# A change to a kernel

A Trainium2 kernel in raw Bass. Each change is traced through the code before it is run; then its result is given, and at the end why.

## The inputs

From the reference program:

~~~python
kernel_name = 'mk_conv_seq_d1_conv_nchw192_8aa788'
_drawn_inputs = setup_inputs
def setup_inputs(seed: int = 0):
    np.random.seed(seed)
    _w = jnp.asarray
    def _rec_inputs():
        import jax
        import jax.numpy as jnp
        _gk = jax.random.key(seed)
        x = -0.0001538 + 1 * jax.random.normal(jax.random.fold_in(_gk, 1), (8, 192, 64, 64), jnp.float32)
        return x
    x = _rec_inputs()
    def _L0_conv_setup():
        import jax, jax.numpy as jnp
        import numpy as np
        LATENT = 96
        RDK = LATENT ** 0.5
        key = jax.random.key(seed)
        k1, k2, k3, k4, k5 = jax.random.split(key, 5)
        B, C, H, W = (8, 192, 64, 64)
        x = jax.random.normal(k1, (B, C, H, W), dtype=jnp.float32)
        Wt = jax.random.normal(k2, (3 * LATENT, C), dtype=jnp.float32) * 0.05
        bt = jax.random.normal(k3, (3 * LATENT,), dtype=jnp.float32) * 0.05
        Wd = jax.random.normal(k4, (C, LATENT), dtype=jnp.float32) * 0.05
        bd = jax.random.normal(k5, (C,), dtype=jnp.float32) * 0.05
        return {'x': x, 'Wt': Wt, 'bt': bt, 'Wd': Wd, 'bd': bd}
    _L0_conv_all = _L0_conv_setup()
    _L0_conv_in = {k: v for k, v in _L0_conv_all.items() if k in ('Wt', 'bt', 'Wd', 'bd', )}
    del _L0_conv_all
    return {
        "x": x,
        "L0_conv_Wt": _L0_conv_in["Wt"],
        "L0_conv_bt": _L0_conv_in["bt"],
        "L0_conv_Wd": _L0_conv_in["Wd"],
        "L0_conv_bd": _L0_conv_in["bd"],
    }
def setup_inputs(seed=0):
    import zlib
    import numpy as np
    out = dict(_drawn_inputs(seed))
    spreads = {}
    factors = {'L0_conv_Wt': 4.226}
    for name, (base, spread) in spreads.items():
        noise = np.random.default_rng([zlib.crc32(name.encode()), seed]).standard_normal(out[name].shape)
        drawn = base * np.exp(spread * noise) if base else spread * noise
        out[name] = jnp.asarray(drawn.astype(out[name].dtype))
    for name, factor in factors.items():
        out[name] = (out[name] * factor).astype(out[name].dtype)
    return out
~~~

## The kernel

This version passes the check below.

~~~python
from contextlib import ExitStack
import concourse.bass as bass
from concourse import mybir
F32 = mybir.dt.float32
F32R = mybir.dt.float32r
ALU = mybir.AluOpType
ACT = mybir.ActivationFunctionType
AX = mybir.AxisListType
def attention_conv_kernel(nc, x, wt, bt, wd, out):
    B, C, N = x.shape
    L = wd.shape[0] - 1
    W3 = 3 * L
    P = 128
    R = C - P
    HALVES = 2
    CH = C // HALVES
    CHUNK = 512
    CHUNKS = N // CHUNK
    QT = N // P
    KT = CHUNK // P
    QB = N // CHUNK
    MAXES = KT * QB
    VG = 4
    MADE = 3 * QB
    SCALE = float(L) ** -0.5
    RING = 4
    LAG = 2
    STAGES = 4
    XRING = 4
    INVERT_SLOT = 6
    PROJECT_SLOT = [16, 19]
    MAX_IN_SLOT = [[n for n in range(MAXES) if 1 + n * 26 // MAXES == t] for t in range(QT)]
    LAST_PROJECT_SLOT = [16, 18]
    LAST_MAX_IN_SLOT = [[t - 6] if t >= 6 else [] for t in range(QT)]
    TILES = [(kind, i) for i in range(QB - 1) for kind in "kqv"]
    TILES = TILES[:-1] + [("q", QB - 1), ("k", QB - 1), ("v", QB - 2), ("v", QB - 1)]
    TILE_SLOTS = {("k", 0): 3}
    for i in range(QB - 1):
        TILE_SLOTS.setdefault(("k", i), 4 * i + {4: 4, 5: 3}.get(i, 2))
        TILE_SLOTS["q", i] = 4 * i + (5 if i == 4 else 4)
        TILE_SLOTS["v", i] = 4 * i + (6 if i in (3, 4) else 5)
    del TILE_SLOTS["v", QB - 2]
    TILE_IN_SLOT = {t: TILES.index(tile) for tile, t in TILE_SLOTS.items()}
    SPLIT_IN_SLOT = {max(0, 4 * i - 2) + part: (i, part) for i in range(QB) for part in range(2)}
    IN_SLOTS = len(TILE_IN_SLOT)
    Q_LAST = TILES.index(("q", QB - 1))
    TILE_BANK = []
    for u in range(len(TILES)):
        TILE_BANK.append(0 if u == 0 or TILES[u] == ("v", 3) else 1 - TILE_BANK[-1])
    BEFORE_PROJECT = TILES.index(("k", 3))
    AFTER_PROJECT = TILES.index(("k", 4))
    def tile_before(u):
        return max([w + 1 for w in range(u) if TILE_BANK[w] == TILE_BANK[u]], default=0)
    def tiles_of(i):
        return max(u for u, (_, w) in enumerate(TILES) if w == i) + 1
    def last_q(n):
        return TILES.index(("q", n // KT)) + 1
    FIRST_LEFT = QT - 6
    TAIL = [("tile", IN_SLOTS), ("pv", QT - 2), ("max", FIRST_LEFT), ("max", FIRST_LEFT + 1),
            ("max", MAXES - 4), ("max", MAXES - 3), ("tile", IN_SLOTS + 1), ("max", MAXES - 2), ("max", MAXES - 1),
            ("pv", QT - 1), ("tile", IN_SLOTS + 2), ("tile", IN_SLOTS + 3)]
    START = []
    for u, (kind, i) in enumerate(TILES[:IN_SLOTS]):
        START.append(("tile", u))
        if u > 1 and kind != "q":
            START += [("max", n) for n in (range(KT * i, KT * i + 2) if kind == "v" else range(KT * i - 2, KT * i))]
    START += [("max", n) for n in range(KT * (QB - 2), FIRST_LEFT)]
    START += [e for e in TAIL if e[0] != "pv"]
    START_DVE = []
    for e in START:
        if e[0] == "max" and START_DVE and START_DVE[-1][0] == "tile":
            held = START_DVE.pop()
            START_DVE += [e, held]
        elif e[0] == "max" and len(START_DVE) > 1 and START_DVE[-2][0] == "max":
            START_DVE.insert(-1, e)
        else:
            START_DVE.append(e)
    y_view = out.rearrange("b (h c) n -> b c h n", h=HALVES)
    x_view = x.rearrange("b (h c) n -> b c h n", h=HALVES)
    ctx = ExitStack()
    with ctx:
        def sb(name, shape, dt=F32):
            return ctx.enter_context(nc.sbuf_tensor(name, shape, dt))
        def bank(name):
            return ctx.enter_context(nc.psum_tensor(name, [P, CHUNK], F32))
        def sem(name):
            return ctx.enter_context(nc.semaphore(name))
        x_stage = sb("x_stage", [P, STAGES, 2, CHUNK])
        x_hi = sb("x_hi", [P, XRING, 2, CHUNK], F32R)
        x_lo = sb("x_lo", [P, XRING, 2, CHUNK], F32R)
        wa_in = sb("wa_in", [P, W3])
        wa_hi = sb("wa_hi", [P, W3], F32R)
        wa_lo = sb("wa_lo", [P, W3], F32R)
        wb_mix = sb("wb_mix", [P, W3], F32R)
        wb_bias = sb("wb_bias", [R + 2, W3], F32R)
        bias_lo = sb("bias_lo", [R + 2, W3], F32R)
        wd_hi = sb("wd_hi", [L + 1, C], F32R)
        wd_lo = sb("wd_lo", [L + 1, C], F32R)
        q_hi = sb("q_hi", [L + 1, N], F32R)
        q_lo = sb("q_lo", [L, N], F32R)
        k_hi = sb("k_hi", [L + 1, N], F32R)
        k_lo = sb("k_lo", [L, N], F32R)
        v_hi = sb("v_hi", [P, QT, L + 2], F32R)
        v_lo = sb("v_lo", [P, QT, L + 2], F32R)
        k_max = sb("k_max", [L, KT, P], F32R)
        part_max = sb("part_max", [P, KT, QB])
        neg_max = sb("neg_max", [P, KT], F32R)
        p_hi = sb("p_hi", [P, RING, CHUNK], F32R)
        p_lo = sb("p_lo", [P, RING, CHUNK], F32R)
        acc_sb = sb("acc_sb", [L + 1, CHUNK])
        sums = sb("sums", [P, KT])
        inverse = sb("inverse", [P, KT])
        inverse_row = sb("inverse_row", [1, CHUNK])
        inverse_all = sb("inverse_all", [P, CHUNK])
        att = sb("att", [L + 1, CHUNK])
        att_hi = sb("att_hi", [L + 1, CHUNK], F32R)
        att_lo = sb("att_lo", [L + 1, CHUNK], F32R)
        x_res = sb("x_res", [CH, HALVES, CHUNK])
        y_sb = sb("y_sb", [CH, HALVES, CHUNK])
        wb_in = x_stage[:, STAGES - 2, 1, 0:W3]
        bias_in = x_stage[R:R + 2, STAGES - 1, 0, 0:W3]
        wd_in = x_stage[0:L + 1, STAGES - 1, 1, 0:C]
        s_bank = [bank(f"s_bank{i}") for i in range(RING)]
        m_bank = [bank(f"m_bank{i}") for i in range(2)]
        y_bank = bank("y_bank")
        acc_bank = bank("acc_bank")
        tile_banks = [s_bank[RING - 1], y_bank]
        def s_of(t, making):
            return s_bank[t % (RING - 1 if making else RING)][:, :]
        weights_in = sem("weights_in")
        w_hi_done = sem("w_hi_done")
        w_lo_done = sem("w_lo_done")
        bias_moved = sem("bias_moved")
        ones_set = sem("ones_set")
        x_in = [sem(f"x_in{i}") for i in range(STAGES)]
        x_hi_done = sem("x_hi_done")
        x_lo_done = sem("x_lo_done")
        made = sem("made")
        hi_done = sem("hi_done")
        lo_done = sem("lo_done")
        k_copied = sem("k_copied")
        max_made = sem("max_made")
        max_taken = sem("max_taken")
        neg_max_done = sem("neg_max_done")
        max_row_in = sem("max_row_in")
        s_made = sem("s_made")
        p_hi_done = sem("p_hi_done")
        p_done = sem("p_done")
        p_lo_done = sem("p_lo_done")
        pv_done = sem("pv_done")
        acc_out = sem("acc_out")
        sums_in = sem("sums_in")
        inverse_done = sem("inverse_done")
        inverse_row_in = sem("inverse_row_in")
        inverse_spread = sem("inverse_spread")
        att_done = sem("att_done")
        y_made = sem("y_made")
        x_res_in = sem("x_res_in")
        y_done = sem("y_done")
        y_out = sem("y_out")
        def cols(j):
            return bass.ds(j * CHUNK, CHUNK)
        def is_zero(v):
            return isinstance(v, int) and v == 0
        def walk(eng, start, chunk):
            start()
            chunk(0, 0, 0, first=True)
            with eng.Fori(0, B - 1) as b:
                c = b * CHUNKS
                with eng.Fori(1, CHUNKS - 1) as j:
                    chunk(c + j, b, j)
                chunk(c + CHUNKS - 1, b, CHUNKS - 1, making=True)
                chunk(c + CHUNKS, b + 1, 0, first=True)
            c = (B - 1) * CHUNKS
            with eng.Fori(1, CHUNKS - 1) as j:
                chunk(c + j, B - 1, j)
            chunk(c + CHUNKS - 1, B - 1, CHUNKS - 1, final=True)
        def load_x(eng, b, j):
            stage = j % STAGES
            for dst, c0, c1, part in ((slice(0, R), P, C, 1), (slice(R, P), P, C, 1), (slice(0, P), 0, P, 0)):
                eng.dma_start(x_stage[dst, stage, part, :], x[b, c0:c1, cols(j)]).then_inc(x_in[stage], 16)
        block = ctx.enter_context(nc.Block())
        @block.sync
        def _(sp):
            def y_stored(c):
                sp.wait_ge(y_out, 16 * (c + 1))
            def move_max_row(c, j, stored=None):
                sp.wait_ge(neg_max_done, c + 1)
                if stored is not None:
                    y_stored(stored)
                row = k_hi[L:L + 1, cols(j)].rearrange("o (p t) -> o p t", t=KT)
                sp.dma_start(row.bitcast(F32), neg_max[:, :].bitcast(F32)).then_inc(max_row_in, 16)
            def finish(c, b, j):
                sp.dma_start(x_res[:, :, :], x_view[b, :, :, cols(j)]).then_inc(x_res_in, 16)
                sp.wait_ge(acc_out, c + 1)
                sp.dma_start(sums[:, :], acc_sb[0:1, :].rearrange("o (p t) -> o p t", t=KT)).then_inc(sums_in, 16)
                sp.wait_ge(inverse_done, c + 1)
                sp.dma_start(inverse_row[0:1, :].rearrange("o (p t) -> o p t", t=KT), inverse[:, :])\
                    .then_inc(inverse_row_in, 16)
                sp.wait_ge(inverse_row_in, 16 * (c + 1))
                sp.dma_start(inverse_all[:, :], inverse_row[0:1, None, :].to_broadcast([1, P, CHUNK]))\
                    .then_inc(inverse_spread, 16)
                sp.wait_ge(y_done, HALVES * (c + 1))
                sp.dma_start(y_view[b, :, :, cols(j)], y_sb[:, :, :]).then_inc(y_out, 16)
            def start():
                move_max_row(0, 0)
            def chunk(c, b, j, first=False, making=False, final=False):
                if making:
                    sp.wait_ge(made, MADE * (b + 1))
                    for i in range(2):
                        load_x(sp, b + 1, i)
                if not first:
                    finish(c - 1, b, j - 1)
                elif not is_zero(c):
                    finish(c - 1, b - 1, CHUNKS - 1)
                if final:
                    y_stored(c - 1)
                else:
                    move_max_row(c + 1, 0 if making else j + 1, None if is_zero(c) else c - 1)
            for src, dst in ((wt[0:P, :], wa_in[:, :]), (wt[P:C, :], wb_in[0:R, :]), (wt[P:C, :], wb_in[R:P, :]),
                             (bt.to_broadcast([2, W3]), bias_in), (wd, wd_in)):
                sp.dma_start(dst, src).then_inc(weights_in, 16)
            for j in range(2):
                load_x(sp, 0, j)
            sp.wait_ge(w_lo_done, 4)
            sp.dma_start(wb_bias[R + 1:R + 2, :].bitcast(F32), bias_lo[R:R + 1, :].bitcast(F32)).then_inc(bias_moved, 16)
            walk(sp, start, chunk)
            finish(B * CHUNKS - 1, B - 1, CHUNKS - 1)
            y_stored(B * CHUNKS - 1)
        @block.gpsimd
        def _(pool):
            def split_x(b, j):
                for part, rows in ((0, P), (1, R)):
                    pool.wait_ge(x_hi_done, 2 * (QB * b + j) + part + 1)
                    nc.gpsimd.tensor_tensor(x_lo[0:rows, j % XRING, part, :], x_stage[0:rows, j % STAGES, part, :],
                                            x_hi[0:rows, j % XRING, part, :], ALU.subtract).then_inc(x_lo_done, 1)
            def finish(c):
                pool.wait_ge(inverse_spread, 16 * (c + 1))
                for dst in (att, att_hi):
                    nc.gpsimd.tensor_tensor(dst[:, :], acc_sb[:, :], inverse_all[0:L + 1, :], ALU.mult)\
                        .then_inc(att_done, 1)
                pool.wait_ge(att_done, 3 * c + 2)
                nc.gpsimd.tensor_tensor(att_lo[:, :], att[:, :], att_hi[:, :], ALU.subtract).then_inc(att_done, 1)
            def start():
                for j in range(QB):
                    split_x(0, j)
            def chunk(c, b, j, first=False, making=False, final=False):
                if making:
                    for i in range(3):
                        split_x(b + 1, i)
                if not is_zero(c):
                    finish(c - 1)
                if making:
                    for i in range(3, QB):
                        split_x(b + 1, i)
            nc.gpsimd.memset(v_hi[:, :, 0:1].bitcast(F32), 1.0).then_inc(ones_set, 1)
            nc.gpsimd.memset(v_lo[:, :, 0:1].bitcast(F32), 0.0).then_inc(ones_set, 1)
            walk(pool, start, chunk)
            finish(B * CHUNKS - 1)
        @block.tensor
        def _(pe):
            def max_product(c, n):
                if n == 0:
                    pe.wait_ge(k_copied, c + 1)
                if n >= 2:
                    pe.wait_ge(max_taken, MAXES * c + n - 1)
                kt, qb = n % KT, n // KT
                nc.tensor.matmul(m_bank[n % 2][:, :], k_max[:, kt, :], q_hi[0:L, qb * CHUNK:(qb + 1) * CHUNK],
                                 start=True, stop=True).then_inc(max_made, 1)
            def max_product_made(b, n):
                if n % KT == 0:
                    pe.wait_ge(hi_done, MADE * b + last_q(n))
                max_product(CHUNKS * b, n)
            def make_tile(b, u, c=None):
                kind, i = TILES[u]
                if tile_before(u):
                    pe.wait_ge(lo_done, MADE * b + tile_before(u))
                if u == AFTER_PROJECT and c is not None:
                    pe.wait_ge(y_done, HALVES * c)
                pe.wait_ge(x_lo_done, 2 * (QB * b + i + 1))
                r = i % XRING
                dst = tile_banks[TILE_BANK[u]]
                if kind == "v":
                    s = slice(L, 2 * L)
                    for t in range(VG):
                        q = slice(t * P, (t + 1) * P)
                        o = dst[:, t * L:(t + 1) * L]
                        nc.tensor.matmul(o, x_stage[:, i % STAGES, 0, q], wa_in[:, s], start=True, stop=False)
                        nc.tensor.matmul(o, x_hi[:, r, 1, q], wb_mix[:, s], start=False, stop=False)
                        last = nc.tensor.matmul(o, x_lo[0:R + 2, r, 1, q], wb_bias[:, s], start=False, stop=True)
                else:
                    s = slice(0, L) if kind == "q" else slice(2 * L, 3 * L)
                    o = dst[0:L, :]
                    nc.tensor.matmul(o, wa_hi[:, s], x_hi[:, r, 0, :], start=True, stop=False)
                    nc.tensor.matmul(o, wa_lo[:, s], x_hi[:, r, 0, :], start=False, stop=False)
                    nc.tensor.matmul(o, wa_hi[:, s], x_lo[:, r, 0, :], start=False, stop=False)
                    nc.tensor.matmul(o, wb_mix[:, s], x_hi[:, r, 1, :], start=False, stop=False)
                    last = nc.tensor.matmul(o, wb_bias[:, s], x_lo[0:R + 2, r, 1, :], start=False, stop=True)
                last.then_inc(made, 1)
            def start():
                for what, n in START:
                    if what == "tile":
                        make_tile(0, n)
                    else:
                        max_product_made(0, n)
            def add_pv(c, t):
                pe.wait_ge(p_lo_done, QT * c + t + 1)
                for i, (v, p) in enumerate(((v_hi, p_hi), (v_lo, p_hi), (v_hi, p_lo))):
                    last = nc.tensor.matmul(acc_bank[0:L + 1, :], v[:, t, 0:L + 1], p[:, t % RING, :],
                                            start=(t == 0 and i == 0), stop=(t == QT - 1 and i == 2))
                last.then_inc(pv_done, 1)
            def project(c, h):
                if h == 0:
                    pe.wait_ge(att_done, 3 * (c + 1))
                else:
                    pe.wait_ge(y_done, HALVES * c + h)
                s = slice(h * CH, (h + 1) * CH)
                nc.tensor.matmul(y_bank[0:CH, :], wd_hi[:, s], att_hi[:, :], start=True, stop=False)
                nc.tensor.matmul(y_bank[0:CH, :], wd_lo[:, s], att_hi[:, :], start=False, stop=False)
                nc.tensor.matmul(y_bank[0:CH, :], wd_hi[:, s], att_lo[:, :], start=False, stop=True)\
                    .then_inc(y_made, 1)
            def chunk(c, b, j, first=False, making=False, final=False):
                pe.wait_ge(max_row_in, 16 * (c + 1))
                if first:
                    pe.wait_ge(lo_done, MADE * b + Q_LAST + 1)
                projects = LAST_PROJECT_SLOT if making else PROJECT_SLOT
                for t in range(QT):
                    if first and t == RING - 1:
                        pe.wait_ge(lo_done, MADE * (b + 1))
                    q = slice(t * P, (t + 1) * P)
                    dst = s_of(t, making)
                    nc.tensor.matmul(dst, q_hi[:, q], k_hi[:, cols(j)], start=True, stop=False)
                    nc.tensor.matmul(dst, q_hi[0:L, q], k_lo[:, cols(j)], start=False, stop=False)
                    nc.tensor.matmul(dst, q_lo[:, q], k_hi[0:L, cols(j)], start=False, stop=True).then_inc(s_made, 1)
                    if not making and not final:
                        for n in MAX_IN_SLOT[t]:
                            max_product(c + 1, n)
                    if t in projects and not is_zero(c):
                        if making and t == projects[0]:
                            pe.wait_ge(lo_done, MADE * (b + 1) + BEFORE_PROJECT + 1)
                        project(c - 1, projects.index(t))
                    if t == LAG and not is_zero(c):
                        pe.wait_ge(acc_out, c)
                    if t >= LAG:
                        add_pv(c, t - LAG)
                    elif t == 0 and not first:
                        for w in range(QT - LAG, QT):
                            add_pv(c - 1, w)
                    if making:
                        for n in LAST_MAX_IN_SLOT[t]:
                            max_product_made(b + 1, n)
                        if t in TILE_IN_SLOT:
                            make_tile(b + 1, TILE_IN_SLOT[t], c)
                if making:
                    for what, n in TAIL:
                        if what == "tile":
                            make_tile(b + 1, n)
                        elif what == "pv":
                            add_pv(c, n)
                        else:
                            max_product_made(b + 1, n)
                elif final:
                    for t in range(QT - LAG, QT):
                        add_pv(c, t)
            pe.wait_ge(w_lo_done, 4)
            pe.wait_ge(w_hi_done, 4)
            pe.wait_ge(bias_moved, 16)
            pe.wait_ge(ones_set, 4)
            walk(pe, start, chunk)
            for h in range(HALVES):
                project(B * CHUNKS - 1, h)
        @block.scalar
        def _(act):
            def split_x(b, j, part):
                if part == 0:
                    load_next(b, j)
                nc.scalar.activation(x_hi[:, j % XRING, part, :], x_stage[:, j % STAGES, part, :], ACT.Copy)\
                    .then_inc(x_hi_done, 1)
            def load_next(b, j):
                if j >= XRING:
                    act.wait_ge(made, MADE * b + tiles_of(j - XRING))
                if 1 <= j < QB - 1:
                    if j + 1 >= STAGES:
                        act.wait_ge(made, MADE * b + tiles_of(j + 1 - STAGES))
                        act.wait_ge(x_lo_done, 2 * (QB * b + j + 2 - STAGES))
                    elif is_zero(b):
                        act.wait_ge(w_lo_done, 4)
                    load_x(act, b, j + 1)
                act.wait_ge(x_in[j % STAGES], 48 * (QB // STAGES * b + j // STAGES + 1))
            def copy_k(c, j):
                src = k_hi[0:L, cols(j)].rearrange("l (p t) -> l t p", t=KT)
                nc.scalar.activation(k_max[:, :, :], src, ACT.Copy).then_inc(k_copied, 1)
            def store_acc(c):
                act.wait_ge(pv_done, QT * (c + 1))
                nc.scalar.activation(acc_sb[:, :], acc_bank[0:L + 1, :], ACT.Copy).then_inc(acc_out, 1)
            def tile_hi(b, u):
                kind, i = TILES[u]
                act.wait_ge(made, MADE * b + u + 1)
                src = tile_banks[TILE_BANK[u]]
                if kind == "v":
                    nc.scalar.activation(v_hi[:, i * VG:(i + 1) * VG, 1:L + 1],
                                         src[:, 0:VG * L].rearrange("p (t l) -> p t l", t=VG), ACT.Copy)\
                        .then_inc(hi_done, 1)
                else:
                    dst = q_hi if kind == "q" else k_hi
                    nc.scalar.activation(dst[0:L, i * CHUNK:(i + 1) * CHUNK], src[0:L, :], ACT.Copy)\
                        .then_inc(hi_done, 1)
                if u == 0:
                    act.wait_ge(hi_done, MADE * b + 1)
                    copy_k(b * CHUNKS, 0)
            def copy_second_k(b):
                act.wait_ge(hi_done, MADE * b + TILES.index(("k", QB - 1)) + 1)
                act.wait_ge(max_made, MAXES * (CHUNKS * b + 1))
                copy_k(CHUNKS * b + 1, 1)
            def start():
                for part in range(2):
                    split_x(0, 0, part)
                for u, (kind, i) in enumerate(TILES):
                    if kind == "k" and i < QB - 1:
                        for part in range(2):
                            split_x(0, i + 1, part)
                    if u == MADE - 2:
                        copy_second_k(0)
                    tile_hi(0, u)
            def chunk(c, b, j, first=False, making=False, final=False):
                if not first and not making and not final:
                    act.wait_ge(max_made, MAXES * (c + 1))
                    copy_k(c + 1, j + 1)
                for t in range(QT):
                    s = s_of(t, making)
                    act.wait_ge(s_made, QT * c + t + 1)
                    if t >= RING or not first:
                        act.wait_ge(pv_done, QT * c + t - RING + 1)
                    nc.scalar.activation(p_hi[:, t % RING, :], s, ACT.Exp, scale=SCALE).then_inc(p_hi_done, 1)
                    nc.scalar.activation(s, s, ACT.Exp, scale=SCALE).then_inc(p_done, 1)
                    if t == 0 and not first:
                        store_acc(c - 1)
                    if making:
                        if t in SPLIT_IN_SLOT:
                            split_x(b + 1, *SPLIT_IN_SLOT[t])
                        if t in TILE_IN_SLOT:
                            tile_hi(b + 1, TILE_IN_SLOT[t])
                if making:
                    for what, n in TAIL:
                        if what == "tile":
                            if n == MADE - 2:
                                copy_second_k(b + 1)
                            tile_hi(b + 1, n)
                        elif what == "pv" and n == QT - 1:
                            store_acc(c)
                elif final:
                    store_acc(c)
            act.wait_ge(weights_in, 80)
            nc.scalar.activation(wa_hi[:, :], wa_in[:, :], ACT.Copy).then_inc(w_hi_done, 1)
            nc.scalar.activation(wb_mix[:, :], wb_in, ACT.Copy).then_inc(w_hi_done, 1)
            nc.scalar.activation(wb_bias[0:R, :], wb_in[0:R, :], ACT.Copy)
            nc.scalar.activation(wb_bias[R:R + 2, :], bias_in, ACT.Copy).then_inc(w_hi_done, 1)
            nc.scalar.activation(wd_hi[:, :], wd_in, ACT.Copy).then_inc(w_hi_done, 1)
            walk(act, start, chunk)
        @block.vector
        def _(dve):
            def take_max(c, n):
                dve.wait_ge(max_made, MAXES * c + n + 1)
                kt, qb = n % KT, n // KT
                nc.vector.tensor_reduce(part_max[:, kt, qb:qb + 1], m_bank[n % 2][:, :], axis=AX.X, op=ALU.max)\
                    .then_inc(max_taken, 1)
                if n == MAXES - 1:
                    dve.wait_ge(max_taken, MAXES * (c + 1))
                    if not is_zero(c):
                        dve.wait_ge(max_row_in, 16 * c)
                    nc.vector.tensor_reduce(neg_max[:, :], part_max[:, :, :], axis=AX.X, op=ALU.max, negate=True)\
                        .then_inc(neg_max_done, 1)
            def tile_lo(b, u):
                kind, i = TILES[u]
                dve.wait_ge(hi_done, MADE * b + u + 1)
                src = tile_banks[TILE_BANK[u]]
                if kind == "v":
                    at = (slice(None), slice(i * VG, (i + 1) * VG), slice(1, L + 1))
                    nc.vector.tensor_tensor(v_lo[at], src[:, 0:VG * L].rearrange("p (t l) -> p t l", t=VG),
                                            v_hi[at], ALU.subtract).then_inc(lo_done, 1)
                else:
                    hi, lo = (q_hi, q_lo) if kind == "q" else (k_hi, k_lo)
                    at = (slice(0, L), slice(i * CHUNK, (i + 1) * CHUNK))
                    nc.vector.tensor_tensor(lo[at], src[0:L, :], hi[at], ALU.subtract).then_inc(lo_done, 1)
            def start():
                for what, n in START_DVE:
                    if what == "tile":
                        tile_lo(0, n)
                    elif what == "max":
                        take_max(0, n)
            def invert(c):
                dve.wait_ge(sums_in, 16 * (c + 1))
                nc.vector.reciprocal(inverse[:, :], sums[:, :]).then_inc(inverse_done, 1)
            def add_x(c, h):
                if h == 0:
                    dve.wait_ge(x_res_in, 16 * (c + 1))
                dve.wait_ge(y_made, HALVES * c + h + 1)
                nc.vector.tensor_tensor(y_sb[:, h, :], y_bank[0:CH, :], x_res[:, h, :], ALU.add).then_inc(y_done, 1)
            def chunk(c, b, j, first=False, making=False, final=False):
                projects = LAST_PROJECT_SLOT if making else PROJECT_SLOT
                for t in range(QT):
                    if making:
                        for n in LAST_MAX_IN_SLOT[t]:
                            take_max(c + 1, n)
                    elif not final:
                        for n in MAX_IN_SLOT[t]:
                            take_max(c + 1, n)
                    dve.wait_ge(p_done, QT * c + t + 1)
                    nc.vector.tensor_tensor(p_lo[:, t % RING, :], s_of(t, making), p_hi[:, t % RING, :],
                                            ALU.subtract).then_inc(p_lo_done, 1)
                    if not is_zero(c):
                        if t == INVERT_SLOT:
                            invert(c - 1)
                        if t in projects:
                            add_x(c - 1, projects.index(t))
                    if making and t in TILE_IN_SLOT:
                        tile_lo(b + 1, TILE_IN_SLOT[t])
                if making:
                    last_block = KT * (QB - 1)
                    for n in range(FIRST_LEFT, MAXES):
                        if n == last_block:
                            tile_lo(b + 1, IN_SLOTS)
                        take_max(c + 1, n)
                    for u in range(IN_SLOTS + 1, MADE):
                        tile_lo(b + 1, u)
            nc.vector.memset(x_lo[R:R + 2, :, 1, :].bitcast(F32), 1.0).then_inc(ones_set, 1)
            nc.vector.memset(q_hi[L:L + 1, :].bitcast(F32), 1.0).then_inc(ones_set, 1)
            dve.wait_ge(w_hi_done, 4)
            nc.vector.tensor_tensor(wa_lo[:, :], wa_in[:, :], wa_hi[:, :], ALU.subtract).then_inc(w_lo_done, 1)
            nc.vector.tensor_tensor(wb_mix[R:P, :], wb_in[R:P, :], wb_mix[R:P, :], ALU.subtract).then_inc(w_lo_done, 1)
            nc.vector.tensor_tensor(bias_lo[R:R + 2, :], bias_in, wb_bias[R:R + 2, :], ALU.subtract)\
                .then_inc(w_lo_done, 1)
            nc.vector.tensor_tensor(wd_lo[:, :], wd_in, wd_hi[:, :], ALU.subtract).then_inc(w_lo_done, 1)
            walk(dve, start, chunk)
            invert(B * CHUNKS - 1)
            for h in range(HALVES):
                add_x(B * CHUNKS - 1, h)
def kernel(x, L0_conv_Wt, L0_conv_bt, L0_conv_Wd, L0_conv_bd):
    import numpy as np
    import concourse.bacc as bacc
    from concourse.bass_utils import run_bass_kernel_spmd
    x = np.asarray(x)
    w, bt, wd, bd = (np.asarray(a) for a in (L0_conv_Wt, L0_conv_bt, L0_conv_Wd, L0_conv_bd))
    B, C, H, W = x.shape
    arrays = {
        "x_dram": np.ascontiguousarray(x.reshape(B, C, H * W)),
        "wt_dram": np.ascontiguousarray(w.T),
        "bt_dram": np.ascontiguousarray(bt[None]),
        "wd_dram": np.ascontiguousarray(np.concatenate([bd[None], wd.T])),
    }
    nc = bacc.Bacc("TRN2", target_bir_lowering=False, num_devices=1)
    args = [nc.dram_tensor(n, a.shape, mybir.dt.from_np(a.dtype), kind="ExternalInput").ap() for n, a in arrays.items()]
    out = nc.dram_tensor("out_dram", arrays["x_dram"].shape, mybir.dt.from_np(x.dtype), kind="ExternalOutput").ap()
    attention_conv_kernel(nc, *args, out)
    r = run_bass_kernel_spmd(nc, [arrays], core_ids=[0])
    return r.results[0]["out_dram"].reshape(B, C, H, W)
~~~

## The check

Each version is built for the chip and then run in the instruction-level simulator with its race detector on. The run must end, and the outputs must be finite and agree with the reference within bounds. A version can fail by a data race, a semaphore race, a deadlock, NaN or inf, wrong values, a read of memory that it has not written, or a refusal by the build. The simulator fills memory that was never written with NaN and refuses most reads of bytes that still belong to an earlier tile.

## Change 1, to the kernel above

~~~diff
--- before.py
+++ after.py
@@ -12,6 +12,8 @@
     W3 = 3 * L
     P = 128
     R = C - P
+    BIAS_LO = R + 32
+    RB = BIAS_LO + 1
     HALVES = 2
     CH = C // HALVES
     CHUNK = 512
@@ -30,6 +32,8 @@
     INVERT_SLOT = 6
     PROJECT_SLOT = [16, 19]
     MAX_IN_SLOT = [[n for n in range(MAXES) if 1 + n * 26 // MAXES == t] for t in range(QT)]
+    FIRST_MAX_IN_SLOT = [[n for n in range(MAXES) if (1 if n < 2 else 3 + (n - 2) * 25 // (MAXES - 2)) == t]
+                         for t in range(QT)]
     LAST_PROJECT_SLOT = [16, 18]
     LAST_MAX_IN_SLOT = [[t - 6] if t >= 6 else [] for t in range(QT)]
     TILES = [(kind, i) for i in range(QB - 1) for kind in "kqv"]
@@ -47,10 +51,13 @@
     TILE_BANK = []
     for u in range(len(TILES)):
         TILE_BANK.append(0 if u == 0 or TILES[u] == ("v", 3) else 1 - TILE_BANK[-1])
+    START_BANK = [u % 4 for u in range(len(TILES) - 3)] + [1, 0, 1]
     BEFORE_PROJECT = TILES.index(("k", 3))
     AFTER_PROJECT = TILES.index(("k", 4))
-    def tile_before(u):
-        return max([w + 1 for w in range(u) if TILE_BANK[w] == TILE_BANK[u]], default=0)
+    def banks_of(b):
+        return START_BANK if isinstance(b, int) else TILE_BANK
+    def tile_before(banks, u):
+        return max([w + 1 for w in range(u) if banks[w] == banks[u]], default=0)
     def tiles_of(i):
         return max(u for u, (_, w) in enumerate(TILES) if w == i) + 1
     def last_q(n):
@@ -92,8 +99,7 @@
         wa_hi = sb("wa_hi", [P, W3], F32R)
         wa_lo = sb("wa_lo", [P, W3], F32R)
         wb_mix = sb("wb_mix", [P, W3], F32R)
-        wb_bias = sb("wb_bias", [R + 2, W3], F32R)
-        bias_lo = sb("bias_lo", [R + 2, W3], F32R)
+        wb_bias = sb("wb_bias", [RB, W3], F32R)
         wd_hi = sb("wd_hi", [L + 1, C], F32R)
         wd_lo = sb("wd_lo", [L + 1, C], F32R)
         q_hi = sb("q_hi", [L + 1, N], F32R)
@@ -118,20 +124,22 @@
         x_res = sb("x_res", [CH, HALVES, CHUNK])
         y_sb = sb("y_sb", [CH, HALVES, CHUNK])
         wb_in = x_stage[:, STAGES - 2, 1, 0:W3]
-        bias_in = x_stage[R:R + 2, STAGES - 1, 0, 0:W3]
+        bias_in = x_stage[:, STAGES - 1, 0, 0:W3]
         wd_in = x_stage[0:L + 1, STAGES - 1, 1, 0:C]
         s_bank = [bank(f"s_bank{i}") for i in range(RING)]
         m_bank = [bank(f"m_bank{i}") for i in range(2)]
         y_bank = bank("y_bank")
         acc_bank = bank("acc_bank")
-        tile_banks = [s_bank[RING - 1], y_bank]
+        tile_banks = [s_bank[RING - 1], y_bank, s_bank[0], s_bank[1]]
         def s_of(t, making):
             return s_bank[t % (RING - 1 if making else RING)][:, :]
         weights_in = sem("weights_in")
+        bias_zeros_set = sem("bias_zeros_set")
         w_hi_done = sem("w_hi_done")
         w_lo_done = sem("w_lo_done")
-        bias_moved = sem("bias_moved")
-        ones_set = sem("ones_set")
+        columns_set = sem("columns_set")
+        q_ones_set = sem("q_ones_set")
+        x_ones_set = sem("x_ones_set")
         x_in = [sem(f"x_in{i}") for i in range(STAGES)]
         x_hi_done = sem("x_hi_done")
         x_lo_done = sem("x_lo_done")
@@ -217,13 +225,11 @@
                     y_stored(c - 1)
                 else:
                     move_max_row(c + 1, 0 if making else j + 1, None if is_zero(c) else c - 1)
-            for src, dst in ((wt[0:P, :], wa_in[:, :]), (wt[P:C, :], wb_in[0:R, :]), (wt[P:C, :], wb_in[R:P, :]),
-                             (bt.to_broadcast([2, W3]), bias_in), (wd, wd_in)):
+            for src, dst in ((wt[0:P, :], wa_in[:, :]), (bt.to_broadcast([RB - R, W3]), bias_in[R:RB, :]),
+                             (wt[P:C, :], wb_in[0:R, :]), (wt[P:C, :], wb_in[R:P, :]), (wd, wd_in)):
                 sp.dma_start(dst, src).then_inc(weights_in, 16)
             for j in range(2):
                 load_x(sp, 0, j)
-            sp.wait_ge(w_lo_done, 4)
-            sp.dma_start(wb_bias[R + 1:R + 2, :].bitcast(F32), bias_lo[R:R + 1, :].bitcast(F32)).then_inc(bias_moved, 16)
             walk(sp, start, chunk)
             finish(B * CHUNKS - 1, B - 1, CHUNKS - 1)
             y_stored(B * CHUNKS - 1)
@@ -253,10 +259,12 @@
                 if making:
                     for i in range(3, QB):
                         split_x(b + 1, i)
-            nc.gpsimd.memset(v_hi[:, :, 0:1].bitcast(F32), 1.0).then_inc(ones_set, 1)
-            nc.gpsimd.memset(v_lo[:, :, 0:1].bitcast(F32), 0.0).then_inc(ones_set, 1)
+            nc.gpsimd.memset(v_hi[:, :, 0:1].bitcast(F32), 1.0).then_inc(columns_set, 1)
+            nc.gpsimd.memset(v_lo[:, :, 0:1].bitcast(F32), 0.0).then_inc(columns_set, 1)
+            pool.wait_ge(columns_set, 2)
+            nc.gpsimd.memset(q_hi[L:L + 1, :].bitcast(F32), 1.0).then_inc(q_ones_set, 1)
+            pool.wait_ge(q_ones_set, 1)
             walk(pool, start, chunk)
-            finish(B * CHUNKS - 1)
         @block.tensor
         def _(pe):
             def max_product(c, n):
@@ -273,13 +281,14 @@
                 max_product(CHUNKS * b, n)
             def make_tile(b, u, c=None):
                 kind, i = TILES[u]
-                if tile_before(u):
-                    pe.wait_ge(lo_done, MADE * b + tile_before(u))
+                before = tile_before(banks_of(b), u)
+                if before:
+                    pe.wait_ge(lo_done, MADE * b + before)
                 if u == AFTER_PROJECT and c is not None:
                     pe.wait_ge(y_done, HALVES * c)
-                pe.wait_ge(x_lo_done, 2 * (QB * b + i + 1))
+                pe.wait_ge(x_hi_done, 2 * (QB * b + i + 1))
                 r = i % XRING
-                dst = tile_banks[TILE_BANK[u]]
+                dst = tile_banks[banks_of(b)[u]]
                 if kind == "v":
                     s = slice(L, 2 * L)
                     for t in range(VG):
@@ -287,15 +296,16 @@
                         o = dst[:, t * L:(t + 1) * L]
                         nc.tensor.matmul(o, x_stage[:, i % STAGES, 0, q], wa_in[:, s], start=True, stop=False)
                         nc.tensor.matmul(o, x_hi[:, r, 1, q], wb_mix[:, s], start=False, stop=False)
-                        last = nc.tensor.matmul(o, x_lo[0:R + 2, r, 1, q], wb_bias[:, s], start=False, stop=True)
+                        last = nc.tensor.matmul(o, x_lo[0:RB, r, 1, q], wb_bias[:, s], start=False, stop=True)
                 else:
                     s = slice(0, L) if kind == "q" else slice(2 * L, 3 * L)
                     o = dst[0:L, :]
                     nc.tensor.matmul(o, wa_hi[:, s], x_hi[:, r, 0, :], start=True, stop=False)
                     nc.tensor.matmul(o, wa_lo[:, s], x_hi[:, r, 0, :], start=False, stop=False)
+                    nc.tensor.matmul(o, wb_mix[:, s], x_hi[:, r, 1, :], start=False, stop=False)
+                    pe.wait_ge(x_lo_done, 2 * (QB * b + i + 1))
                     nc.tensor.matmul(o, wa_hi[:, s], x_lo[:, r, 0, :], start=False, stop=False)
-                    nc.tensor.matmul(o, wb_mix[:, s], x_hi[:, r, 1, :], start=False, stop=False)
-                    last = nc.tensor.matmul(o, wb_bias[:, s], x_lo[0:R + 2, r, 1, :], start=False, stop=True)
+                    last = nc.tensor.matmul(o, wb_bias[:, s], x_lo[0:RB, r, 1, :], start=False, stop=True)
                 last.then_inc(made, 1)
             def start():
                 for what, n in START:
@@ -333,7 +343,7 @@
                     nc.tensor.matmul(dst, q_hi[0:L, q], k_lo[:, cols(j)], start=False, stop=False)
                     nc.tensor.matmul(dst, q_lo[:, q], k_hi[0:L, cols(j)], start=False, stop=True).then_inc(s_made, 1)
                     if not making and not final:
-                        for n in MAX_IN_SLOT[t]:
+                        for n in (FIRST_MAX_IN_SLOT if first else MAX_IN_SLOT)[t]:
                             max_product(c + 1, n)
                     if t in projects and not is_zero(c):
                         if making and t == projects[0]:
@@ -362,10 +372,11 @@
                 elif final:
                     for t in range(QT - LAG, QT):
                         add_pv(c, t)
+            pe.wait_ge(columns_set, 2)
+            pe.wait_ge(q_ones_set, 1)
+            pe.wait_ge(x_ones_set, 1)
+            pe.wait_ge(w_hi_done, 4)
             pe.wait_ge(w_lo_done, 4)
-            pe.wait_ge(w_hi_done, 4)
-            pe.wait_ge(bias_moved, 16)
-            pe.wait_ge(ones_set, 4)
             walk(pe, start, chunk)
             for h in range(HALVES):
                 project(B * CHUNKS - 1, h)
@@ -396,7 +407,7 @@
             def tile_hi(b, u):
                 kind, i = TILES[u]
                 act.wait_ge(made, MADE * b + u + 1)
-                src = tile_banks[TILE_BANK[u]]
+                src = tile_banks[banks_of(b)[u]]
                 if kind == "v":
                     nc.scalar.activation(v_hi[:, i * VG:(i + 1) * VG, 1:L + 1],
                                          src[:, 0:VG * L].rearrange("p (t l) -> p t l", t=VG), ACT.Copy)\
@@ -453,8 +464,10 @@
             act.wait_ge(weights_in, 80)
             nc.scalar.activation(wa_hi[:, :], wa_in[:, :], ACT.Copy).then_inc(w_hi_done, 1)
             nc.scalar.activation(wb_mix[:, :], wb_in, ACT.Copy).then_inc(w_hi_done, 1)
+            act.wait_ge(bias_zeros_set, 1)
             nc.scalar.activation(wb_bias[0:R, :], wb_in[0:R, :], ACT.Copy)
-            nc.scalar.activation(wb_bias[R:R + 2, :], bias_in, ACT.Copy).then_inc(w_hi_done, 1)
+            nc.scalar.activation(wb_bias[R:R + 1, :], bias_in[R:R + 1, :], ACT.Copy)
+            nc.scalar.activation(wb_bias[BIAS_LO:RB, :], bias_in[BIAS_LO:RB, :], ACT.Copy).then_inc(w_hi_done, 1)
             nc.scalar.activation(wd_hi[:, :], wd_in, ACT.Copy).then_inc(w_hi_done, 1)
             walk(act, start, chunk)
         @block.vector
@@ -473,7 +486,7 @@
             def tile_lo(b, u):
                 kind, i = TILES[u]
                 dve.wait_ge(hi_done, MADE * b + u + 1)
-                src = tile_banks[TILE_BANK[u]]
+                src = tile_banks[banks_of(b)[u]]
                 if kind == "v":
                     at = (slice(None), slice(i * VG, (i + 1) * VG), slice(1, L + 1))
                     nc.vector.tensor_tensor(v_lo[at], src[:, 0:VG * L].rearrange("p (t l) -> p t l", t=VG),
@@ -503,7 +516,7 @@
                         for n in LAST_MAX_IN_SLOT[t]:
                             take_max(c + 1, n)
                     elif not final:
-                        for n in MAX_IN_SLOT[t]:
+                        for n in (FIRST_MAX_IN_SLOT if first else MAX_IN_SLOT)[t]:
                             take_max(c + 1, n)
                     dve.wait_ge(p_done, QT * c + t + 1)
                     nc.vector.tensor_tensor(p_lo[:, t % RING, :], s_of(t, making), p_hi[:, t % RING, :],
@@ -523,18 +536,28 @@
                         take_max(c + 1, n)
                     for u in range(IN_SLOTS + 1, MADE):
                         tile_lo(b + 1, u)
-            nc.vector.memset(x_lo[R:R + 2, :, 1, :].bitcast(F32), 1.0).then_inc(ones_set, 1)
-            nc.vector.memset(q_hi[L:L + 1, :].bitcast(F32), 1.0).then_inc(ones_set, 1)
+            nc.vector.memset(wb_bias[R:BIAS_LO, :].bitcast(F32), 0.0).then_inc(bias_zeros_set, 1)
+            nc.vector.memset(x_lo[R:RB, :, 1, :].bitcast(F32), 1.0).then_inc(x_ones_set, 1)
+            dve.wait_ge(w_hi_done, 1)
+            nc.vector.tensor_tensor(wa_lo[:, :], wa_in[:, :], wa_hi[:, :], ALU.subtract).then_inc(w_lo_done, 1)
+            dve.wait_ge(w_hi_done, 2)
+            nc.vector.tensor_tensor(wb_mix[R:P, :], wb_in[R:P, :], wb_mix[R:P, :], ALU.subtract).then_inc(w_lo_done, 1)
+            dve.wait_ge(w_hi_done, 3)
+            nc.vector.tensor_tensor(wb_bias[BIAS_LO:RB, :], bias_in[BIAS_LO:RB, :], wb_bias[BIAS_LO:RB, :],
+                                    ALU.subtract).then_inc(w_lo_done, 1)
             dve.wait_ge(w_hi_done, 4)
-            nc.vector.tensor_tensor(wa_lo[:, :], wa_in[:, :], wa_hi[:, :], ALU.subtract).then_inc(w_lo_done, 1)
-            nc.vector.tensor_tensor(wb_mix[R:P, :], wb_in[R:P, :], wb_mix[R:P, :], ALU.subtract).then_inc(w_lo_done, 1)
-            nc.vector.tensor_tensor(bias_lo[R:R + 2, :], bias_in, wb_bias[R:R + 2, :], ALU.subtract)\
-                .then_inc(w_lo_done, 1)
             nc.vector.tensor_tensor(wd_lo[:, :], wd_in, wd_hi[:, :], ALU.subtract).then_inc(w_lo_done, 1)
             walk(dve, start, chunk)
-            invert(B * CHUNKS - 1)
+            c = B * CHUNKS - 1
+            invert(c)
+            dve.wait_ge(inverse_spread, 16 * (c + 1))
+            for dst in (att, att_hi):
+                nc.vector.tensor_tensor(dst[:, :], acc_sb[:, :], inverse_all[0:L + 1, :], ALU.mult)\
+                    .then_inc(att_done, 1)
+            dve.wait_ge(att_done, 3 * c + 2)
+            nc.vector.tensor_tensor(att_lo[:, :], att[:, :], att_hi[:, :], ALU.subtract).then_inc(att_done, 1)
             for h in range(HALVES):
-                add_x(B * CHUNKS - 1, h)
+                add_x(c, h)
 def kernel(x, L0_conv_Wt, L0_conv_bt, L0_conv_Wd, L0_conv_bd):
     import numpy as np
     import concourse.bacc as bacc
~~~

### Trace

1. Hunks in order. Constants: R=64, L=96, QB=8, MADE=24, MAXES=32.
- `BIAS_LO`=96, `RB`=97.
- `FIRST_MAX_IN_SLOT`: new slots for max products in first chunks.
- `START_BANK`, `banks_of`, `tile_before(banks,u)`: four banks for batch 0's tiles.
- `wb_bias` grows to 97 partitions; `bias_lo` goes.
- `bias_in` spans 128 partitions; `tile_banks` gains `s_bank[0]`, `s_bank[1]`; new semaphores `bias_zeros_set`, `columns_set`, `q_ones_set`, `x_ones_set`.
- SP: bias broadcast to rows 64..96; the bias DMA and its `w_lo_done` wait go.
- Pool: takes the `q_hi` ones memset; the last `finish` goes.
- PE `make_tile`: top wait becomes `x_hi_done`; `x_lo_done` wait only in the q/k branch; K=97.
- PE: new slots, new opening waits.
- ACT: new banks; bias copies to rows 64 and 96.
- DVE: new banks and slots, memsets, staged `w_hi_done` waits, the final `att` work.

2. TILES: u=3i+0,1,2 is k_i,q_i,v_i up to u=19 (k6=18, q6=19); then q7=20, k7=21, v6=22, v7=23. `make_tile(b + 1, …)` is only reached with `making=True`, inside `Fori(0, B - 1)`, where b is a loop value, so `TILE_BANK` is used; `start()` passes the int 0 and gets `START_BANK`. PE, ACT and DVE all call `banks_of(b)` with the same kind of b, so the three agree.

3. Does a v tile read `x_lo` before Pool writes it? The v branch reads `x_lo[0:RB, r, 1, q]` with no `x_lo_done` wait of its own. Every v_i follows k_i or q_i on PE, which executes `pe.wait_ge(x_lo_done, 2 * (QB * b + i + 1))` between matmuls. Start: v0 (u=2) follows k0, threshold 2, covering both parts of chunk 0. v6 and v7 follow q7, threshold 16. Making chunk: k0 slot 3, q0 slot 4, v0 slot 5; k4 slot 20, q4 21, v4 22; k5 23, q5 24, v5 25; the TAIL order is q7, k7, v6, v7. The earlier wait holds the queue, so the read is covered.

4. Are the reads before the inner wait covered? They touch `x_hi[:, r, 0/1]` and, for v, `x_stage[:, i % STAGES, 0, q]`. `x_hi_done` rises by 2 per chunk, so 2(8b+i+1) means both ACT copies of chunk i finished, and those followed `act.wait_ge(x_in[...])`. For i=0, b=0: 2; i=7, b=7: 128. Overwrites stay behind `made >= MADE*b + tiles_of(...)`, and `made` rides on the last matmul; the Trainium skill, "TensorE: Matmul & The Clock Gate", states matmuls complete in program order. Closed by those thresholds.

5. Four banks at start. `START_BANK`: u%4 for u=0..20, then 1,0,1. `tile_before` gives u=4→1, u=20→17, u=21→18, u=22 (bank 0)→21, u=23 (bank 1)→22. Each waits on `lo_done`, the last reader of that bank, which itself follows `hi_done`. Into chunk 0: `s_bank[0]` (index 2) last holds u=18, `s_bank[1]` (index 3) u=19; `pe.wait_ge(lo_done, MADE * b + Q_LAST + 1)` is 21 and covers both. `s_bank[3]` last holds u=22, first written at t=3 after `lo_done >= 24`. `y_bank` (u=23) is next written by `project` in chunk 1, after that same wait.

6. Deadlock at start? `START_DVE` keeps tiles in order and only moves maxes ahead. Head: PE t0,t1,t2,m0,m1,t3,m2,m3,t4; DVE t0,t1,m0,m1,t2,m2,m3,t3. PE waits on `lo_done` are now for tiles as old or older than before up to u=21 (u=21: 18). Tail: PE t20,m26..m29,t21,m30,m31,t22,t23; DVE m24..m29,t20,t21-swapped-after m30,m31. t22 needs `lo_done` 21 (t20, after m29, which needs only PE work before t21). t23 needs 22 (t21's lo, after m31, made before t22). `max_row_in` needs m31 only. No cycle forms.

7. `FIRST_MAX_IN_SLOT`: n=0,1 at t=1; n=2 at t=3; n=31 at 3+29·25//30=27. Slots are monotone and hold all 32, identical on PE and DVE. m2 at t=3 waits `max_taken >= 32c+1`, from DVE's `take_max` at its t=1, which needs only m0, m1 and `p_done` for t=0. In a first chunk DVE reaches t=1 after its tail `tile_lo`s, which depend on PE tail tiles already issued. The q_hi reads by max products follow `lo_done >= …21`. Counts per chunk stay 32.

8. Bias arithmetic. `wb_bias` rows 0..63 hold hi weights, row 64 bias hi, rows 65..95 zero from `memset(wb_bias[R:BIAS_LO…], 0.0)`, row 96 becomes bias minus hi. `x_lo[R:RB, :, 1, :]` is all ones; Pool writes only rows 0..63 of part 1. The sum is hi+lo, as before. All 97 rows of both operands are written. Starts 64 and 96 are quadrant starts; the DVE subtract has both inputs at partition 96. `bias_in[R:RB]` is filled by the DMA of 33 rows, and `weights_in` still totals 5×16=80.

9. Bias ordering. Row 64 is written by the DVE memset and then ACT; `act.wait_ge(bias_zeros_set, 1)` orders them. The third `w_hi_done` increment sits on the row-96 copy, and `dve.wait_ge(w_hi_done, 3)` precedes the in-place subtract. The two copies without increments are read by PE after `w_hi_done >= 4`; the Trainium skill, "PSUM — Partial Sum Buffer", gives ScalarE a strict FIFO queue, and increments on later instructions of that queue follow them. Thresholds 1 and 2 match `wa_hi` and `wb_mix`, all from one engine. Stage 3 and stage 2 are reloaded after `act.wait_ge(w_lo_done, 4)` at j=1.

10. Removed SP wait. `sp.wait_ge(w_lo_done, 4)` guarded only the deleted DMA; SP's loads go to stages 0 and 1, which hold no weights.

11. Pool memsets. `columns_set` reaches 2, then `q_hi[96:97]` is set and `q_ones_set` reaches 1; Pool waits on both, PE waits on both before any read. Row 96 is disjoint from ACT's `q_hi[0:L]` writes. ACT's later writes to `v_hi[…,1:L+1]` are disjoint from column 0.

12. Final `att` on DVE, c=63. Pool's `finish(62)` ends with `att_done`=189. Can DVE overwrite `att`, `att_hi` while Pool or PE still use them? `project(62,0)` waits `att_done >= 189`; DVE's `add_x(62,h)` waits `y_made` 125 and 126, after PE's reads of `att_hi`, `att_lo`. So Pool's work and increments precede DVE's. `acc_sb` for chunk 63 is covered by `inverse_spread >= 1024`, downstream of `acc_out >= 64` on SP. DVE raises 190, 191; `att_done >= 191` guards the same-engine read; the subtract gives 192, PE's threshold for `project(63,0)`. All inputs start at partition 0. Could SP's `inverse_all` rewrite hit Pool's read? It follows `inverse_done` 64, after `add_x(62)`. Ordered.

13. No fault was found. The riskiest new access is the v tile's read of `x_lo[0:RB, r, 1, q]`, closed by the `x_lo_done` wait in the preceding q or k tile; next is the start's use of `s_bank[0]` and `s_bank[1]`, closed by the `Q_LAST + 1` wait. The version is expected to pass.

Verdict before the run: it passes the check (chance of passing: 80 in 100).

### Result

The version passed the check.

## Why change 1 passed

A near version failed with a data race:

~~~text
RaceCondition: Serialization hazard (Pool instruction with Q7 core 6 writing SBUF partitions 96-111 then Pool instruction with Q7 core 0 writing SBUF partitions 96-111): the earlier instruction is Pool instruction #6 and engine Pool is only synchronized with Pool instructions through #4 when the current instruction issues; two Q7 cores both reading, or both writing, the same 16 SBUF partitions at the same time can corrupt data and hang the Pool engine (seen on trn2 hardware). Make the Pool engine wait for the earlier instruction's completion before it issues the current one.
Earlier instruction:
[cut]
~~~

From that version to this one (the hunks that bear on the fault; 4 others are left out):

~~~diff
--- before.py
+++ after.py
@@ -138,5 +138,7 @@
         w_hi_done = sem("w_hi_done")
         w_lo_done = sem("w_lo_done")
-        ones_set = sem("ones_set")
+        columns_set = sem("columns_set")
+        q_ones_set = sem("q_ones_set")
+        x_ones_set = sem("x_ones_set")
         x_in = [sem(f"x_in{i}") for i in range(STAGES)]
         x_hi_done = sem("x_hi_done")
@@ -257,7 +260,9 @@
                     for i in range(3, QB):
                         split_x(b + 1, i)
-            nc.gpsimd.memset(v_hi[:, :, 0:1].bitcast(F32), 1.0).then_inc(ones_set, 1)
-            nc.gpsimd.memset(v_lo[:, :, 0:1].bitcast(F32), 0.0).then_inc(ones_set, 1)
-            nc.gpsimd.memset(q_hi[L:L + 1, :].bitcast(F32), 1.0).then_inc(ones_set, 1)
+            nc.gpsimd.memset(v_hi[:, :, 0:1].bitcast(F32), 1.0).then_inc(columns_set, 1)
+            nc.gpsimd.memset(v_lo[:, :, 0:1].bitcast(F32), 0.0).then_inc(columns_set, 1)
+            pool.wait_ge(columns_set, 2)
+            nc.gpsimd.memset(q_hi[L:L + 1, :].bitcast(F32), 1.0).then_inc(q_ones_set, 1)
+            pool.wait_ge(q_ones_set, 1)
             walk(pool, start, chunk)
         @block.tensor
~~~

The place most open to failure is the `q_hi[L:L + 1, :]` ones memset, which this change moves from DVE to Pool. Its operand starts at partition 96. By the checker's rule, Q7 cores in a Pool compute instruction are counted from the operand's start partition, so core 0 writes partitions 96-111. The `v_hi` and `v_lo` column memsets start at partition 0 and cover 128 partitions, so core 6 writes 96-111 there.

The message forbids two cores writing the same 16 partitions at once, whatever the bytes. The Trainium skill, "GPSIMD Engine Reference", adds that consecutive Pool instructions are no barrier between cores.

In the near version the three memsets stand back to back on `ones_set`. Its message names core 6 and then core 0 on 96-111, which fits one of the two column memsets and then the `q_hi` memset, the only printed Pool operand that starts at partition 96; the pair is cut from the message. `pool.wait_ge(columns_set, 2)` closes that pair.

`pool.wait_ge(q_ones_set, 1)` closes the mirror case. The first `split_x` writes `x_lo[0:rows, ...]` with rows 128, again core 6 on 96-111 (its removal alone is not run). In the original kernel the `q_hi` memset ran on DVE and these Pool operands all started at partition 0. The hazard is real on trn2; no chip run is shown.

The trace in hindsight. The outcome was reached without the real reason at the riskiest place. Step 11 noted "Pool waits on both" but closed on disjoint bytes, which do not protect against two Q7 cores on partitions 96-111. The two Pool waits decide the case. Step 13 therefore named other accesses as riskiest.

Step 6 is false in "DVE m24..m29,t20": `START_DVE` runs m22, m23, t18, m24, m25, t19, m26..m29, t20, m30, m31, t21, t22, t23, so t19 lies between m25 and m26. The no-cycle finding holds.

Steps 3, 5, 7, 8, 9 and 12 recount correctly. The pass settles, in the simulator, the `x_lo` coverage of v tiles, the four-bank start and the final `att` on DVE.

To carry over. When an instruction moves onto Pool with an operand that starts at a nonzero partition, count its Q7 cores from that start and compare them with the Pool instructions before and after it. Two different cores writing the same 16 partitions need a completion wait or an explicit drain between them, even on disjoint bytes.
